# A change to a kernel

A Trainium2 kernel in raw Bass. Each change is traced through the code before it is run; then its result is given, and at the end why.

## The inputs

From the reference program:

~~~python
kernel_name = 'mk_rec_standalone_d1_rec_r8_160dc5'
~~~

The reference program's inputs, by name, type and shape:

~~~text
r_items: int32 [512, 50]
r_inputs: int32 [512, 50]
r_alias_inputs: int32 [512, 50]
L0_rec_item_features: float32 [12501, 128]
L0_rec_adj_row: int32 [150000]
L0_rec_adj_col: int32 [150000]
L0_rec_adj_val: float32 [150000]
L0_rec_emb: float32 [12501, 128]
L0_rec_w_1: float32 [256, 128]
L0_rec_w_2: float32 [128, 1]
L0_rec_glu1_w: float32 [128, 128]
L0_rec_glu1_b: float32 [128]
L0_rec_glu2_w: float32 [128, 128]
~~~

## The kernel

This version passes the check below. Parts that the changes do not touch are left out, as marked.

~~~python
from contextlib import ExitStack
import concourse.bass as bass
from concourse import mybir
ALU = mybir.AluOpType
ACT = mybir.ActivationFunctionType
AX_X = mybir.AxisListType.X
F32 = mybir.dt.float32
BF16 = mybir.dt.bfloat16
I32 = mybir.dt.int32
U8 = mybir.dt.uint8
P = 128
W_K = 12.0
EPS = 1e-12
LAYERS = 2
def ge(eng, sem, value):
    if isinstance(value, int) and value <= 0:
        return
    eng.wait_ge(sem, value)
def recommender_program(nc, items, inputs, alias, features, adj_row, adj_col, adj_val, emb,
                        w_1, w_2, glu1_w, glu1_b, glu2_w, out):
    B, L = items.shape
    N, D = emb.shape
    E = adj_row.shape[0]
    BT = B // P
    BUCKET = 256
    NB = -(-N // BUCKET)
    ROWS = NB * BUCKET
    COLS = E // P
    TAIL = E - COLS * P
    C = 8
    SG = 8
    GR = -(-(COLS + 1) // (C * SG))
    R = 4
    NK = -(-(SG * C * P + NB * (R - 1)) // (R * P))
    LC = NK * R
    Q = 4
    ECOLS = (GR * SG + Q) * C
    T = 24
    NT = -(-((E + GR * NB * (R - 1) + NB * (P - 1)) // P) // T) * T
    NST = NT // T
    FAR = float(2 ** 20)
    SR, PR = 8, 4
    assert NST % 2 == 0 and SG % Q == 0 and D == P and 0 < TAIL < P and T % SR == 0 and SR % PR == 0
    LOOP = 2 * min(NST // 2 - 1, L // 2, NB // 2)
    LG = 4
    NG = -(-L // LG)
    NR = 4
    NS = -(-N // 512)
    REM = N - (NS - 1) * 512
    assert 2 * NG >= NS
    TC = [T * (NST * n // 3) for n in range(4)]
    FITS = "a tile's offset is 256 times the buckets that begin at or before it, less one: 0 to ROWS - 256"
    assert T % 4 == 0 and max(TC[n + 1] - TC[n] for n in range(3)) <= 512
    with ExitStack() as ctx:
        def sb(name, shape, dt=F32):
            return ctx.enter_context(nc.sbuf_tensor(name, shape, dt))
        def sem(name):
            return ctx.enter_context(nc.semaphore(name))
        slots = nc.dram_tensor("sorted_edges", [NT * P // R, 2 * R], F32).ap()
        table1 = nc.dram_tensor("table1", [ROWS, D], F32).ap()
        combined = nc.dram_tensor("combined", [ROWS, D], F32).ap()
        acc = sb("acc", [P, ROWS])
        big = sb("big", [P, ROWS])
        ring = sb("ring", [P, 2 * L * D])
        at = [0]
        def carve(base, words, dt=F32):
            v = base[:, at[0]:at[0] + words]
            at[0] += words
            return v if dt == F32 else v.bitcast(dt)
        e_row = carve(big, ECOLS, I32)
        e_col = carve(big, ECOLS, I32)
        bkt_i = carve(big, ECOLS, I32)
        col_f = carve(big, ECOLS)
        e_val = carve(big, ECOLS)
        bkt = carve(big, ECOLS // 2, BF16)
        code = carve(big, ECOLS)
        at_c = big[:, 0:Q * C * 2 * LC].rearrange("p (h t w n) -> p h t w n", h=Q, t=C, w=2)
        assert Q * C * 2 * LC <= 4 * ECOLS
        block_at = carve(big, NK * P)
        iota_c = carve(big, LC * C // 2, BF16).rearrange("p (c t) -> p c t", t=C)
        hot_c = carve(big, Q * LC * C // 2, BF16).rearrange("p (h c t) -> p h c t", h=Q, t=C)
        assert at[0] <= ROWS
        at[0] = 0
        tile_iota = carve(ring, NT)
        tile_ge = carve(ring, NT // 2, BF16)
        oh1 = ring[:, at[0]:at[0] + Q * NB * C // 2].bitcast(BF16).rearrange("p (h b t) -> p h b t", h=Q, t=C)
        at_p = carve(ring, Q * C * P).rearrange("p (h t n) -> p h t n", h=Q, t=C)
        begun = carve(ring, NK * P)
        gofs = carve(ring, GR * NB).rearrange("p (g b) -> p g b", g=GR)
        delta = carve(ring, GR * (NB + 1)).rearrange("p (g b) -> p g b", g=GR)
        dstep = carve(ring, GR * (NB + 1)).rearrange("p (g b) -> p g b", g=GR)
        rank = carve(ring, NB * C).rearrange("p (b t) -> p b t", t=C)
        assert at[0] <= 2 * L * D
        sorted_rows = big[:, 0:-(-NT // P) * 2 * P].rearrange("p (m s w) -> p m s w", w=2, s=P)
        at[0] = 0
        m_lo = carve(ring, NT)
        m_val = carve(ring, NT)
        m_col = carve(ring, NT, I32)
        m_code = ring[:, at[0]:at[0] + NT].bitcast(I32)
        msg = carve(ring, 2 * T * D).rearrange("p (s d) -> p s d", d=D)
        onehot = carve(ring, SR * BUCKET).rearrange("p (s r) -> p s r", r=BUCKET)
        assert at[0] <= 2 * L * D
        at[0] = 0
        nh1 = carve(big, L * P)
        xT = carve(big, 2 * LG * P).rearrange("p (s n) -> p s n", s=2)
        ysum = carve(big, 2 * LG * P).rearrange("p (s n) -> p s n", s=2)
        nh2 = carve(big, 2 * LG * P).rearrange("p (s n) -> p s n", s=2)
        hsum = carve(big, 4 * D).rearrange("p (s d) -> p s d", s=4)
        hrow = carve(big, D)
        hsT = carve(big, P)
        bias2 = carve(big, P)
        beta = carve(big, L)
        sess = carve(big, 4 * D).rearrange("p (s d) -> p s d", s=4)
        selT = carve(big, P)
        junk = carve(big, D)
        rown = carve(big, 8)
        normed = carve(big, NR * 2 * D).rearrange("p (s q d) -> p s q d", s=NR, q=2)
        assert at[0] <= ROWS
        seq = ring[:, :].rearrange("p (h l d) -> p h l d", h=2, l=L)
        stage = sb("stage", [P, 4 * 512 * 2])
        ostage = stage[:, :].rearrange("p (s n) -> p s n", s=4)
        gnr = sb("gnr", [P, 2, 2, D])
# ... lines 123 to 138 left out
        picked = sb("picked", [P, NB])
        at[0] = 0
        counts = [carve(stage, GR * NB, dt).rearrange("p (g b) -> p g b", b=NB) for dt in (F32, I32, F32, F32)]
        gcnt, gpad_i, gpad, gcum = counts
# ... lines 143 to 148 left out
        iota_p = sb("iota_p", [P, P], BF16)
        moved = sb("moved", [P, LC, 2])
        mlo = sb("mlo", [P, 2 * T])
        mval = sb("mval", [P, 2 * T])
# ... lines 153 to 173 left out
        sidf = sb("sidf", [P, L, BT])
        sidi = sb("sidi", [P, L, BT], I32)
        junkl = sb("junkl", [P, BT, L])
        ssq = sb("ssq", [P, 2 * NB])
        ginv = sb("ginv", [P, 2 * NB])
        w1a = sb("w1a", [D, D])
        w1b = sb("w1b", [D, D])
        w2c = sb("w2c", [D, 1])
        g1 = sb("g1", [D, D])
        g2 = sb("g2", [D, D])
        g1T = sb("g1T", [D, D])
        g2T = sb("g2T", [D, D])
        b1c = sb("b1c", [D, 1])
        erow = sb("erow", [L, D])
        eT = sb("eT", [D, L])
        posb = sb("posb", [D, L])
        bank = [ctx.enter_context(nc.psum_tensor(f"bank{i}", [P, 512], F32)) for i in range(8)]
        def in_bank(bt, k, q):
            return bank[q + (2 * (k % 2) if bt == 0 else 0)]
        def octv(b):
            return bank[b][:, 0:NB * C].rearrange("p (b t) -> p b t", t=C)
        s_edge = sem("s_edge")
        s_sess = sem("s_sess")
        s_wts = sem("s_wts")
        s_cst = sem("s_cst")
        s_gate = sem("s_gate")
        s_init = sem("s_init")
        s_zero = sem("s_zero")
        s_v = sem("s_v")
        s_oh1 = sem("s_oh1")
        s_h = sem("s_h")
        s_red = sem("s_red")
        s_ls = sem("s_ls")
        s_lc = sem("s_lc")
        s_lcc = sem("s_lcc")
        s_tge = sem("s_tge")
        s_toff = sem("s_toff")
        s_oh = sem("s_oh")
        s_base = sem("s_base")
        s_rank = sem("s_rank")
        s_rel = sem("s_rel")
        s_hc = sem("s_hc")
        s_hp = sem("s_hp")
        s_val = sem("s_val")
        s_pm = sem("s_pm")
        s_bg = sem("s_bg")
        s_dst = sem("s_dst")
        s_to = sem("s_to")
        s_gev = sem("s_gev")
        s_sct = sem("s_sct")
        s_free = sem("s_free")
        s_mtr = sem("s_mtr")
        s_mtc = sem("s_mtc")
        s_mta = sem("s_mta")
        s_meta = sem("s_meta")
        s_mr = sem("s_mr")
        s_mrdy = sem("s_mrdy")
        s_iota = sem("s_iota")
        s_g = [sem(f"s_g{u}") for u in range(2 * T)]
        s_S = sem("s_S")
        s_mm = sem("s_mm")
        s_acc = sem("s_acc")
        s_t1 = sem("s_t1")
        s_t1a = sem("s_t1a")
        s_t1v = sem("s_t1v")
        s_t1w = sem("s_t1w")
        s_eld = sem("s_eld")
        s_fld = sem("s_fld")
        s_fz = sem("s_fz")
        s_ec = sem("s_ec")
        s_eT = sem("s_eT")
        s_ea = sem("s_ea")
        s_t2 = sem("s_t2")
        s_g2r = sem("s_g2r")
        s_ssq = sem("s_ssq")
        s_cmb = sem("s_cmb")
        s_cw = sem("s_cw")
        s_wT = sem("s_wT")
        s_wTc = sem("s_wTc")
        s_pos = sem("s_pos")
        s_posc = sem("s_posc")
        s_sqv = sem("s_sqv")
        s_nrm = sem("s_nrm")
        s_gi = sem("s_gi")
        s_gn = sem("s_gn")
        s_gnT = sem("s_gnT")
        s_gnc = sem("s_gnc")
        s_sid = sem("s_sid")
        s_sq = s_g[0:2 * NG]
# ... lines 263 to 285 left out
        GRP = 7
        assert NB % GRP == 0
        emb_full = N // P
        emb_rest = N - emb_full * P
# ... lines 290 to 339 left out
        def _(pool):
# ... lines 341 to 353 left out
            pool.iota(iota_p[:, :], [[R, P]], base=0, channel_multiplier=0,
                      allow_small_or_imprecise_dtypes=True).then_inc(s_cst, 1)
            pool.iota(iota_c[:, :, :], [[1, LC], [0, C]], base=0, channel_multiplier=0,
                      allow_small_or_imprecise_dtypes=True).then_inc(s_cst, 1)
            pool.iota(block_at[:, :], [[R, NK * P]], base=0, channel_multiplier=0,
# ... lines 359 to 366 left out
            def opened(n, waits):
                pool.wait_ge(s_gate, n + 1)
                for s, v in waits:
                    ge(pool, s, v)
                pool.tensor_tensor(gate[:, 0:1], gate[:, 1:2], gate[:, 1:2], ALU.add).then_inc(s_gate, 1)
            pool.sem_inc(s_free, 2)
            pool.wait_ge(s_zero, 16)
            with pool.Fori(0, GR) as g:
                opened(g, [(s_gev, g + 2), (s_to, g + 1)])
                for k in range(NK):
                    pool.indirect_dma_start(slots, bass.IndirectOffsetOnAxis(block_to[:, k:k + 1], 0),
                                            moved[:, k * R:(k + 1) * R, :].rearrange("p r w -> p (r w)"), None,
                                            bounds_check=NT * P // R - 1, oob_is_err=False).then_inc(s_sct, 16)
# ... lines 380 to 382 left out
            def gather_step(layer, source, c, h):
                opened(GR + NST * layer + c, [(s_mr, NST * layer + c + 1)])
                for u in range(T):
                    s = h * T + u
                    pool.indirect_dma_start(msg[:, s, :], None, source,
                                            bass.IndirectOffsetOnAxis(cring[:, s:s + 1], 0)).then_inc(s_g[s], 16)
            for layer, source in enumerate((emb, table1)):
                if layer:
                    pool.wait_ge(s_t1w, 16 * (NB // GRP))
                for c in range(2):
                    gather_step(layer, source, c, c)
                with pool.Fori(1, NST // 2) as i:
                    for h in range(2):
                        gather_step(layer, source, 2 * i + h, h)
            pool.wait_ge(s_cw, 16 * (NB // GRP))
            pool.wait_ge(s_sid, 1)
            for bt in range(BT):
                half = bt % 2
                if bt >= 2:
                    pool.wait_ge(s_ss, bt - 1)
                for l in range(L):
                    pool.indirect_dma_start(seq[:, half, l, :], None, combined,
                                            bass.IndirectOffsetOnAxis(sidi[:, l, bt:bt + 1], 0)
                                            ).then_inc(s_sq[half * NG + l // LG], 16)
        @block.scalar
        def _(act):
            for dst, src in ((it_i, items), (al_i, alias), (in_i, inputs)):
                act.dma_start(dst[:, :, :], src.rearrange("(b p) l -> p b l", p=P)).then_inc(s_sess, 16)
            act.dma_start(w1a[:, :], w_1[0:D, :]).then_inc(s_wts, 16)
            act.dma_start(w1b[:, :], w_1[D:2 * D, :]).then_inc(s_wts, 16)
            act.dma_start(w2c[:, :], w_2).then_inc(s_wts, 16)
            act.dma_start(g1[:, :], glu1_w).then_inc(s_wts, 16)
            act.dma_start(g2[:, :], glu2_w).then_inc(s_wts, 16)
            act.dma_start(b1c[:, :], glu1_b.rearrange("(p o) -> p o", o=1)).then_inc(s_wts, 16)
            act.dma_start(erow[:, :], emb[0:L, :]).then_inc(s_wts, 16)
            act.wait_ge(s_wT, 3)
            act.copy(g1T[:, :], bank[5][:, 0:D]).then_inc(s_wTc, 1)
            act.copy(g2T[:, :], bank[5][:, D:2 * D]).then_inc(s_wTc, 1)
            act.copy(eT[:, :], bank[5][:, 2 * D:2 * D + L]).then_inc(s_wTc, 1)
            act.wait_ge(s_pos, 1)
            act.copy(posb[:, :], bank[6][:, 0:L]).then_inc(s_posc, 1)
            def evacuate():
                act.copy(moved[:, :, :].rearrange("p c w -> p w c"),
                         bank[4][:, 0:2 * LC].rearrange("p (w c) -> p w c", w=2)).then_inc(s_gev, 1)
            act.wait_ge(s_init, 5)
            with act.Fori(0, GR) as g:
                for s in range(SG):
                    n, r = SG * g + s, s % Q
                    act.wait_ge(s_hc, n + 2)
                    act.wait_ge(s_pm, n + 1)
                    act.copy(idle[:, r:r + 1], ones[:, 0:1])
                    for t in range(C):
                        if s == 1 and t == C // 2:
                            act.wait_ge(s_pm, SG * g + 4)
                            act.wait_ge(s_free, g + 1)
                            evacuate()
                        for q, what in enumerate((code, e_val)):
                            last = act.activation(at_c[:, r, t, q, :], hot_c[:, r, :, t], ACT.Copy,
                                                  scale=what[:, bass.ds(n * C + t, 1)])
                        last.then_inc(s_val, 1)
            act.wait_ge(s_pm, SG * GR + 4)
            act.wait_ge(s_free, GR + 1)
            evacuate()
            for m in range(-(-NT // P)):
                w = min(P, NT - P * m)
                act.wait_ge(s_mtr, m + 1)
                act.copy(m_val[:, m * P:m * P + w], bank[2 + m % 2][:, 0:w]).then_inc(s_mta, 1)
            def fetch(layer, c, h):
                ge(act, s_mm, NT * layer + T * (c - 1))
                act.copy(mlo[:, h * T:(h + 1) * T], m_lo[:, bass.ds(c * T, T)])
                act.copy(mval[:, h * T:(h + 1) * T], m_val[:, bass.ds(c * T, T)])
                act.copy(cring[:, h * T:(h + 1) * T], m_col[:, bass.ds(c * T, T)]).then_inc(s_mr, 1)
            act.wait_ge(s_to, GR)
            act.copy(bank[7][:, 0:BUCKET], iota_r[:, :]).then_inc(s_iota, 1)
            act.wait_ge(s_mrdy, 1)
            act.wait_ge(s_mta, -(-NT // P))
            for c in range(2):
                fetch(0, c, c)
            with act.Fori(1, NST // 2) as i:
                for h in range(2):
                    fetch(0, 2 * i + h, h)
            for g in range(0, NB, 2):
                act.wait_ge(s_t1, g + 1)
                act.copy(big[:, 2 * D * g:2 * D * (g + 1)], bank[5][:, 0:2 * D]).then_inc(s_t1a, 1)
            for c in range(2):
                fetch(1, c, c)
            act.wait_ge(s_eld, 32)
            def emb_rows(c, h):
                act.wait_ge(s_eT, c + 1)
                act.copy(idle[:, h:h + 1], ones[:, 0:1])
                act.copy(gnr[:, h, :, :], big_rows[:, bass.ds(2 * c, 2), :]).then_inc(s_ec, 1)
            with act.Fori(0, LOOP // 2) as i:
                for h in range(2):
                    emb_rows(2 * i + h, h)
                    fetch(1, 2 * i + h + 2, h)
            for c in range(LOOP, max(NB, NST - 2)):
# ... lines 479 to 502 left out
            def tanh_step(bt, k):
                m, w = NG * bt + k, min(LG, L - LG * k)
                act.wait_ge(s_z, m + 1)
                ge(act, s_y, NG * (bt - 1) + k + 1)
                for j in range(w):
                    l = LG * k + j
                    last = act.activation(nh1[:, l * P:(l + 1) * P], in_bank(bt, k, 1)[:, j * P:(j + 1) * P],
                                          ACT.Tanh, bias=posb[:, L - 1 - l:L - l])
                last.then_inc(s_th, 1)
            def read_in(bt, k):
                if bt >= BT:
                    return
                m, w = NG * bt + k, min(LG, L - LG * k)
                if k < NG:
                    act.wait_ge(s_x, m + 1)
                    ge(act, s_z, m - 1)
                    act.copy(xT[:, m % 2, 0:w * P], in_bank(bt, k, 0)[:, 0:w * P]).then_inc(s_xc, 1)
                if k:
                    tanh_step(bt, k - 1)
# ... lines 522 to 542 left out
        def _(dve):
            dve.memset(e_row[:, COLS:ECOLS], -1).then_inc(s_init, 1)
            dve.memset(e_col[:, COLS:ECOLS], 0).then_inc(s_init, 1)
            dve.memset(e_val[:, COLS:ECOLS], 0.0).then_inc(s_init, 1)
            dve.memset(lstart[:, GR, :], 0.0).then_inc(s_init, 1)
            dve.memset(place_p[:, 1, :], 0.0)
# ... lines 549 to 551 left out
            def link(ins):
                chain[0] += 1
                ins.then_inc(s_v, 1)
                dve.wait_ge(s_v, chain[0])
# ... lines 556 to 558 left out
            link(dve.tensor_copy(bkt, bkt_i))
            dve.sem_inc(s_red, 1)
            dve.wait_ge(s_cst, 14)
            def count_step(n, q):
                dve.wait_ge(s_h, n + 1)
                dve.tensor_tensor(oh1[:, q, :, :], iota_bc[:, :, :],
                                  bkt[:, bass.ds(n * C, C)].unsqueeze(1).broadcast_to([P, NB, C]),
                                  ALU.is_equal).then_inc(s_oh1, 1)
            for q in range(Q):
                count_step(q, q)
            with dve.Fori(0, GR) as g:
                for s in range(SG):
                    count_step(SG * g + s + Q, s % Q)
                dve.wait_ge(s_h, SG * (g + 1) + Q)
                dve.tensor_reduce(gcnt[:, bass.ds(g, 1), :].rearrange("p o b -> p (o b)"), octv(4), AX_X, ALU.add
                                  ).then_inc(s_red, 1)
            dve.wait_ge(s_red, GR + 1)
            link(dve.tensor_scalar(gpad_i[:, :, :], gcnt[:, :, :], float(R - 1), None, ALU.add))
            link(dve.tensor_single_scalar(gpad_i[:, :, :], gpad_i[:, :, :], -R, ALU.bitwise_and))
            link(dve.tensor_copy(gpad[:, :, :], gpad_i[:, :, :]))
            for g in range(GR):
                last = dve.tensor_tensor_scan(gcum[:, g, :], ones[:, 0:NB], gpad[:, g, :], 0.0, ALU.mult, ALU.add)
            link(last)
            dve.tensor_copy(lstart[:, 0:GR, NB:NB + 1], gcum[:, :, NB - 1:NB])
            link(dve.tensor_tensor(lstart[:, 0:GR, 0:NB], gcum[:, :, :], gpad[:, :, :], ALU.subtract))
            link(dve.tensor_reduce(tot[:, :], gpad[:, :, :].rearrange("p g b -> p b g"), AX_X, ALU.add))
            link(dve.tensor_scalar(toti[:, :], tot[:, :], float(P - 1), None, ALU.add))
            link(dve.tensor_single_scalar(toti2[:, :], toti[:, :], P.bit_length() - 1, ALU.arith_shift_right))
            link(dve.tensor_copy(ntile[:, :], toti2[:, :]))
            link(dve.tensor_tensor_scan(cum[:, :], ones[:, 0:NB], ntile[:, :], 0.0, ALU.mult, ALU.add))
            link(dve.tensor_tensor(start[:, :], cum[:, :], ntile[:, :], ALU.subtract))
            link(dve.tensor_scalar(gofs[:, 0, :], start[:, :], float(P), None, ALU.mult))
            for g in range(1, GR):
                link(dve.tensor_tensor(gofs[:, g, :], gofs[:, g - 1, :], gpad[:, g - 1, :], ALU.add))
            dve.memset(delta[:, :, NB:NB + 1], FAR)
            link(dve.tensor_tensor(delta[:, :, 0:NB], gofs[:, :, :], lstart[:, 0:GR, 0:NB], ALU.subtract))
            link(dve.tensor_scalar(delta[:, :, :], delta[:, :, :], 1.0 / R, None, ALU.mult))
            dve.tensor_copy(dstep[:, :, 0:1], delta[:, :, 0:1])
            dve.tensor_tensor(dstep[:, :, 1:NB + 1], delta[:, :, 1:NB + 1], delta[:, :, 0:NB], ALU.subtract).then_inc(s_ls, 1)
            link(dve.tensor_tensor_reduce(picked[0:NB, :], start[0:NB, :], ident[0:NB, 0:NB], 1.0, 0.0,
                                          ALU.mult, ALU.add, startc[0:NB, :]))
            dve.tensor_scalar(tile_ge[0:NB, :], tile_iota[0:NB, :], startc[0:NB, 0:1], None, ALU.is_ge).then_inc(s_tge, 1)
            dve.wait_ge(s_lc, 1)
            dve.tensor_copy(lscol[:, :], bank[5][0:NB + 1, 0:GR])
            dve.tensor_copy(dscol[:, :], bank[5][0:NB + 1, GR:2 * GR]).then_inc(s_lcc, 1)
            dve.wait_ge(s_tge, 2)
            for n in range(3):
                a, b = TC[n], TC[n + 1]
                dve.tensor_scalar(tile_off[0:1, a:b], bank[5 + n][0:1, 0:b - a], -1.0, float(BUCKET),
                                  ALU.add, ALU.mult).then_inc(s_toff, 1)
            link(dve.tensor_single_scalar(bkt_i, e_row, BUCKET - 1, ALU.bitwise_and))
            link(dve.tensor_scalar(col_f, e_col, 0.0, float(N - 1), ALU.max, ALU.min))
            link(dve.scalar_tensor_tensor(code, col_f, float(BUCKET), bkt_i, ALU.mult, ALU.add))
            link(dve.scalar_tensor_tensor(code, bkt, 0.0, code, ALU.is_ge, ALU.mult))
            dve.memset(at_c[:, 2:4, :, :, :], 0.0).then_inc(s_init, 1)
            def build(n, h):
                dve.tensor_tensor(oh[:, h, :, :], iota_bc[:, :, :],
                                  bkt[:, bass.ds(n * C, C)].unsqueeze(1).broadcast_to([P, NB, C]),
                                  ALU.is_equal).then_inc(s_oh, 1)
            def hot_columns(n, r):
                dve.wait_ge(s_val, C * n + 1)
                dve.tensor_tensor(hot_c[:, r, :, :], iota_c[:, :, :],
                                  place_c[:, r % 2, :].unsqueeze(1).broadcast_to([P, LC, C]), ALU.is_equal).then_inc(s_hc, 1)
            def hot_partitions(n, r, part):
                t = slice(part * C // 2, (part + 1) * C // 2)
                if part == 0:
                    dve.wait_ge(s_pm, n + 1)
                dve.tensor_tensor(at_p[:, r, t, :], iota_p[:, :].unsqueeze(1).broadcast_to([P, C // 2, P]),
                                  place_p[:, r % 2, t].unsqueeze(2).broadcast_to([P, C // 2, P]),
                                  ALU.is_equal).then_inc(s_hp, 1)
            def sort_step(g, s, v):
                n, h = SG * g + s, s % 2
                dve.wait_ge(s_rank, n + 1)
                if s < SG - 1:
                    dve.tensor_tensor(base[:, 1 - h, :], base[:, h, :], bank[2 + h][:, 0:NB], ALU.add).then_inc(s_base, 1)
                else:
                    dve.tensor_copy(base[:, 1 - h, :], lstart[:, bass.ds(g + 1, 1), 0:NB].rearrange("p o b -> p (o b)")
                                    ).then_inc(s_base, 1)
                dve.tensor_tensor(rank[:, :, :], octv(h), oh[:, h, :, :], ALU.mult).then_inc(s_rel, 1)
                dve.wait_ge(s_v, v)
                hot_columns(n, (s - 1) % Q)
                dve.wait_ge(s_rel, n + 3)
                dve.tensor_reduce(posf[:, :], rank[:, :, :].rearrange("p b t -> p t b"), AX_X, ALU.add).then_inc(s_v, 1)
                hot_partitions(n, (s - 1) % Q, 0)
                dve.wait_ge(s_v, v + 1)
                dve.tensor_copy(posi[:, :], posf[:, :]).then_inc(s_v, 1)
                hot_partitions(n, (s - 1) % Q, 1)
                dve.wait_ge(s_v, v + 2)
                dve.tensor_single_scalar(place_i[:, 0, :], posi[:, :], (P - 1) * R, ALU.bitwise_and)
                dve.tensor_scalar(place_i[:, 1, :], posi[:, :], P.bit_length() - 1, -R,
                                  ALU.arith_shift_right, ALU.bitwise_and)
                dve.tensor_single_scalar(place_i[:, 2, :], posi[:, :], R - 1, ALU.bitwise_and).then_inc(s_v, 1)
                build(n + 2, h)
                dve.wait_ge(s_v, v + 3)
                dve.tensor_copy(place_p[:, h, :], place_i[:, 0, :])
                dve.tensor_tensor(place_c[:, h, :], place_i[:, 1, :], place_i[:, 2, :], ALU.add).then_inc(s_v, 1)
            def targets(g, part):
                if part == 0:
                    dve.tensor_copy(dsnow[:, :], dscol[:, bass.ds(g, 1)])
                    dve.tensor_scalar(begun[0:NB + 1, :], block_at[0:NB + 1, :], lscol[:, bass.ds(g, 1)], None,
                                      ALU.is_ge).then_inc(s_bg, 1)
                else:
                    dve.wait_ge(s_dst, g + 1)
                    dve.wait_ge(s_free, g + 2)
                    dve.tensor_tensor(block_to[:, :], bank[7][:, 0:NK], block_id[:, :], ALU.add).then_inc(s_to, 1)
            v0 = chain[0]
            dve.wait_ge(s_lcc, 1)
            dve.sem_inc(s_rel, 2)
            dve.tensor_copy(base[:, 0, :], lstart[:, 0, 0:NB]).then_inc(s_base, 1)
            build(0, 0)
            build(1, 1)
            dve.sem_inc(s_val, Q * C + 1)
            dve.sem_inc(s_hp, 2)
            with dve.Fori(0, GR) as g:
                for s in range(SG):
                    sort_step(g, s, v0 + 4 * (SG * g + s))
                    if s == 1:
                        targets(g, 0)
                    if s == SG - 1:
                        targets(g, 1)
            chain[0] = v0 + 4 * SG * GR
            dve.wait_ge(s_v, chain[0])
            hot_columns(SG * GR, Q - 1)
            hot_partitions(SG * GR, Q - 1, 0)
            hot_partitions(SG * GR, Q - 1, 1)
            for m in range(-(-NT // P)):
                w = min(P, NT - P * m)
                dve.wait_ge(s_mtr, m + 1)
                dve.tensor_copy(m_code[:, m * P:m * P + w], bank[m % 2][:, 0:w]).then_inc(s_mtc, 1)
            dve.wait_ge(s_mtc, -(-NT // P))
            dve.tensor_single_scalar(m_col, m_code, BUCKET.bit_length() - 1, ALU.arith_shift_right)
            link(dve.tensor_single_scalar(m_code, m_code, BUCKET - 1, ALU.bitwise_and))
            dve.tensor_copy(m_lo, m_code).then_inc(s_mrdy, 1)
            def one_hot(u):
                dve.tensor_scalar(onehot[:, u % SR, :], bank[7][:, 0:BUCKET], mlo[:, u:u + 1], mval[:, u:u + 1],
                                  ALU.is_equal, ALU.mult).then_inc(s_S, 1)
            def session_inputs():
                dve.wait_ge(s_sess, 48)
                dve.tensor_copy(al_f[:, :, :], al_i[:, :, :])
                link(dve.tensor_copy(it_f[:, :, :], it_i[:, :, :]))
                link(dve.tensor_scalar(it_n[:, :, :], it_f[:, :, :], 0.0, float(N), ALU.is_lt, ALU.mult))
                link(dve.tensor_tensor(it_f[:, :, :], it_f[:, :, :], it_n[:, :, :], ALU.add))
                link(dve.tensor_scalar(it_n[:, :, :], it_f[:, :, :], 0.0, float(N - 1), ALU.max, ALU.min))
                link(dve.tensor_scalar(mask[:, :, :], in_i[:, :, :], 0.0, None, ALU.not_equal))
                link(dve.tensor_reduce(mcnt[:, :], mask[:, :, :], AX_X, ALU.add))
                link(dve.reciprocal(mrec[:, :], mcnt[:, :]))
                for bt in range(BT):
                    link(dve.tensor_scalar(maskn[:, bt, :], mask[:, bt, :], mrec[:, bt:bt + 1], None, ALU.mult))
            def session_rows(l, v):
                dve.wait_ge(s_v, v + l)
                for bt in range(BT):
                    last = dve.scalar_tensor_tensor(junkl[:, bt, :], iota_l[:, :], al_f[:, bt, bass.ds(l, 1)],
                                                    it_n[:, bt, :], ALU.is_equal, ALU.mult,
                                                    accum_out=sidf[:, bass.ds(l, 1), bt])
                last.then_inc(s_v, 1)
            def add_embeddings(c, h):
                dve.wait_ge(s_eT, c + 3)
                dve.wait_ge(s_acc, NT + T * (c + 1) + 1)
                dve.tensor_tensor(acc[:, bass.ds(2 * D * c, 2 * D)], acc[:, bass.ds(2 * D * c, 2 * D)],
                                  bank[5 + h][:, 0:2 * D], ALU.add).then_inc(s_ea, 1)
            def round_step(layer, c, h, last=False):
                _, offs = nc.values_load_multi_w_load_instructions(
                    tile_off[:, bass.ds(c * T, T)], engines=[mybir.EngineType.DVE],
                    min_val=0, max_val=ROWS - BUCKET, skip_runtime_bounds_check_because=FITS)
                for u in range(T):
                    j = NT * layer + T * c + u
                    dve.wait_ge(s_mm, j + 1)
                    if not last or u + SR < T:
                        if u + SR == T:
                            dve.wait_ge(s_mr, NST * layer + c + 2)
# ... lines 729 to 731 left out
                    if layer and u == 0:
                        dve.wait_ge(s_ea, c + 2 if not isinstance(c, int) else min(c, NB) + 2)
                    dve.tensor_tensor(acc[:, bass.ds(off, BUCKET)], acc[:, bass.ds(off, BUCKET)],
                                      bank[u % PR][:, 0:BUCKET], ALU.add).then_inc(s_acc, 1)
                if layer == 0 and not (isinstance(c, int) and c >= L):
                    session_rows(c, v1)
                if layer == 1 and not (isinstance(c, int) and c >= NB):
                    add_embeddings(c, h)
            dve.sem_inc(s_acc, 1)
            dve.wait_ge(s_zero, 16)
            dve.wait_ge(s_iota, 1)
            for layer in range(LAYERS):
# ... lines 744 to 749 left out
                else:
                    dve.sem_inc(s_ea, 2)
                with dve.Fori(0, LOOP // 2) as i:
                    for h in range(2):
# ... lines 754 to 767 left out
            for g in range(NB):
                cols = slice(2 * D * g, 2 * D * (g + 1))
                dve.wait_ge(s_g2r, g + 1)
                dve.scalar_tensor_tensor(ring[:, cols], acc[:, cols], 1.0 / (LAYERS + 1), big[:, cols],
                                         ALU.mult, ALU.add).then_inc(s_cmb, 1)
            v2 = chain[0]
            dve.wait_ge(s_cmb, NB)
            for n in range(2 * (NB // 2)):
# ... lines 776 to 778 left out
                last = dve.tensor_tensor_reduce(hsum[:, n % 4, :], acc[:, cols], acc[:, cols],
                                                1.0 / (LAYERS + 1) ** 2, 0.0, ALU.mult, ALU.add,
                                                ssq[:, 2 * g + n % 2:2 * g + n % 2 + 1]).then_inc(s_v, 1)
                chain[0] += 1
            dve.wait_ge(s_v, chain[0])
            dve.sem_inc(s_sqv, 1)
            dve.wait_ge(s_nrm, 1)
            dve.tensor_scalar(ginv[:, :], ginv[:, :], EPS, None, ALU.max).then_inc(s_gi, 1)
            dve.wait_ge(s_gi, 1)
            dve.reciprocal(ginv[:, :], ginv[:, :]).then_inc(s_gi, 1)
            dve.wait_ge(s_gi, 2)
            dve.tensor_scalar(ginv2[:, :], ginv[:, :], 1.0 / (LAYERS + 1), None, ALU.mult).then_inc(s_gi, 1)
            for g in range(NB):
                dve.wait_ge(s_gnT, g + 1)
                dve.tensor_copy(acc[:, 2 * D * g:2 * D * (g + 1)], bank[5 + g % 2][:, 0:2 * D]).then_inc(s_gnc, 1)
            dve.wait_ge(s_cw, 16 * (NB // GRP))
            def read_in(bt, k):
# ... lines 796 to 799 left out
                for l in range(LG * k, min(L, LG * k + LG)):
                    if l >= 2:
                        dve.wait_ge(s_v, h_at[l - 2])
                        last = dve.scalar_tensor_tensor(hsum[:, l % 4, :], seq[:, bt % 2, l, :],
                                                        maskn[:, bt, l:l + 1], hsum[:, (l - 2) % 4, :],
                                                        ALU.mult, ALU.add)
                    else:
                        last = dve.tensor_scalar(hsum[:, l, :], seq[:, bt % 2, l, :], maskn[:, bt, l:l + 1],
                                                 None, ALU.mult)
                    last.then_inc(s_v, 1)
                    chain[0] += 1
# ... lines 811 to 817 left out
            def weigh(bt, k):
                m, w = NG * bt + k, min(LG, L - LG * k)
                dve.wait_ge(s_bt, m + 1)
                dve.tensor_tensor(beta[:, LG * k:LG * k + w], bank[(4, 7)[m % 2]][:, 0:w],
                                  mask[:, bt, LG * k:LG * k + w], ALU.mult).then_inc(s_bm, 1)
                dve.wait_ge(s_bm, m + 1)
                for l in range(LG * k, LG * k + w):
                    if l >= 2:
                        dve.wait_ge(s_v, e_at[l - 2])
                        last = dve.scalar_tensor_tensor(sess[:, l % 4, :], seq[:, bt % 2, l, :], beta[:, l:l + 1],
                                                        sess[:, (l - 2) % 4, :], ALU.mult, ALU.add)
                    else:
                        last = dve.tensor_scalar(sess[:, l, :], seq[:, bt % 2, l, :], beta[:, l:l + 1], None, ALU.mult)
                    last.then_inc(s_v, 1)
                    chain[0] += 1
# ... lines 833 to 836 left out
            for w in range(BT + 1):
# ... lines 838 to 843 left out
                for k in range(NG):
                    if w < BT:
# ... lines 846 to 848 left out
                        dve.tensor_tensor(ysum[:, m % 2, 0:n * P].rearrange("p (l n) -> p l n", n=P),
                                          bank[2 + m % 2][:, 0:n * P].rearrange("p (l n) -> p l n", n=P),
                                          bias2[:, :].unsqueeze(1).broadcast_to([P, n, P]), ALU.add).then_inc(s_ya, 1)
                    if w and k == 0:
                        dve.wait_ge(s_sT, w)
# ... lines 854 to 862 left out
                if w < BT:
# ... lines 864 to 866 left out
                    dve.wait_ge(s_ss, w + 1)
                    dve.tensor_tensor_reduce(sess[:, 0, :], junk[:, :], junk[:, :], 1.0, 0.0, ALU.mult, ALU.add,
                                             rown[:, 0:1]).then_inc(s_sn, 1)
                    dve.wait_ge(s_sn, 5 * w + 2)
# ... lines 871 to 873 left out
                    dve.wait_ge(s_sn, 5 * w + 4)
                    dve.tensor_scalar(sess[:, 1, :], junk[:, :], rown[:, 3:4], W_K, ALU.mult, ALU.mult).then_inc(s_sn, 1)
        @block.tensor
        def _(pe):
            pe.wait_ge(s_wts, 112)
            pe.wait_ge(s_cst, 14)
            pe.transpose(bank[5][:, 0:D], g1[:, :], ident[:, :]).then_inc(s_wT, 1)
            pe.transpose(bank[5][:, D:2 * D], g2[:, :], ident[:, :]).then_inc(s_wT, 1)
            pe.transpose(bank[5][:, 2 * D:2 * D + L], erow[:, :], ident[0:L, 0:L]).then_inc(s_wT, 1)
            pe.wait_ge(s_wTc, 3)
            pe.matmul(bank[6][:, 0:L], w1a[:, :], eT[:, :], start=True, stop=True).then_inc(s_pos, 1)
            pe.wait_ge(s_posc, 1)
            pe.sem_inc(s_h, Q)
            with pe.Fori(0, GR) as g:
                pe.wait_ge(s_red, g + 1)
                for s in range(SG):
                    pe.wait_ge(s_oh1, SG * g + s + 1)
                    pe.matmul(octv(4), onesb[:, :], oh1[:, s % Q, :, :], start=(s == 0), stop=(s == SG - 1)
                              ).then_inc(s_h, 1)
            pe.wait_ge(s_ls, 1)
            for g in range(GR):
                pe.matmul(bank[5][0:NB + 1, g:g + 1], lstart[0:1, g, :], ones[0:1, 0:1], start=True, stop=True)
                last = pe.matmul(bank[5][0:NB + 1, GR + g:GR + g + 1], dstep[0:1, g, :], ones[0:1, 0:1],
                                 start=True, stop=True)
            last.then_inc(s_lc, 1)
            pe.wait_ge(s_lcc, 1)
            pe.wait_ge(s_tge, 1)
            for n in range(3):
                a, b = TC[n], TC[n + 1]
                last = pe.matmul(bank[5 + n][0:1, 0:b - a], onesb[0:NB, 0:1], tile_ge[0:NB, a:b], start=True, stop=True)
            last.then_inc(s_tge, 1)
            pe.wait_ge(s_toff, 3)
            def rank_step(n, h):
                pe.wait_ge(s_oh, n + 1)
                pe.wait_ge(s_base, n + 1)
                pe.wait_ge(s_rel, n + 1)
                pe.matmul(octv(h), ones[0:1, 0:P], base[0:1, h, :].unsqueeze(2).broadcast_to([1, NB, C]),
                          start=True, stop=False, skip_group_check=True)
                pe.matmul(octv(h), lower[:, :], oh[:, h, :, :], start=False, stop=False, skip_group_check=True)
                for k in range(1, C):
                    pe.matmul(octv(h)[:, :, k:C], onesb[:, :], oh[:, h, :, 0:C - k], start=False, stop=(k == C - 1),
                              skip_group_check=True)
                for t in range(C):
                    last = pe.matmul(bank[2 + h][:, 0:NB], onesb[:, :], oh[:, h, :, t], start=(t == 0), stop=(t == C - 1))
                last.then_inc(s_rank, 1)
            def permute(n, s):
                r = (s - 2) % Q
                for t in range(C):
                    if t % (C // 2) == 0:
                        pe.wait_ge(s_hp, 2 * n + t // (C // 2) + 1)
                    pe.wait_ge(s_val, C * (n + 2) + t + 2)
                    last = pe.matmul(bank[4][:, 0:2 * LC], at_p[:, r, t, :],
                                     at_c[:, r, t, :, :].rearrange("p w c -> p (w c)"),
                                     start=(s == 2 and t == 0), stop=(s == 1 and t == C - 1),
                                     skip_group_check=True)
                last.then_inc(s_pm, 1)
            pe.wait_ge(s_init, 6)
            pe.matmul(bank[4][:, 0:2 * LC], at_p[:, 2, 0, :], at_c[:, 2, 0, :, :].rearrange("p w c -> p (w c)"),
                      start=True, stop=True)
            pe.sem_inc(s_pm, 2)
            rank_step(0, 0)
            with pe.Fori(0, GR) as g:
                for s in range(SG):
                    n, h = SG * g + s, s % 2
                    rank_step(n + 1, 1 - h)
                    if s == 2:
                        pe.wait_ge(s_gev, g + 1)
                    permute(n, s)
                    if s == 3:
                        pe.wait_ge(s_bg, g + 1)
                        for k in range(NK):
                            last = pe.matmul(bank[7][:, k:k + 1], begun[0:NB + 1, k * P:(k + 1) * P], dsnow[:, :],
                                             start=True, stop=True)
                        last.then_inc(s_dst, 1)
            permute(SG * GR, 0)
            permute(SG * GR + 1, 1)
            pe.wait_ge(s_meta, 32)
            pe.wait_ge(s_rel, 2 + SG * GR)
            for m in range(-(-NT // P)):
                w = min(P, NT - P * m)
                ge(pe, s_mtc, m - 1)
                ge(pe, s_mta, m - 1)
                for q in range(2):
                    last = pe.transpose(bank[2 * q + m % 2][:, 0:w], sorted_rows[0:w, m, :, q], ident[0:w, 0:w])
                last.then_inc(s_mtr, 1)
            def transpose_embeddings(c, h):
                pe.wait_ge(s_ec, c + 1)
                pe.wait_ge(s_ea, c + 1)
                for q in range(2):
                    last = pe.transpose(bank[5 + h][:, q * D:(q + 1) * D], gnr[:, h, q, :], ident[:, :])
                last.then_inc(s_eT, 1)
            def products(layer, c, it, h):
                for u in range(T):
                    j = NT * layer + T * c + u
                    pe.wait_ge(s_g[h * T + u], 16 * ((NST // 2) * layer + it + 1))
                    pe.wait_ge(s_S, j + 1)
                    ge(pe, s_acc, j + 2 - PR)
                    pe.matmul(bank[u % PR][:, 0:BUCKET], msg[:, h * T + u, :], onehot[:, u % SR, :],
                              start=True, stop=True).then_inc(s_mm, 1)
            for layer in range(LAYERS):
                if layer == 1:
                    pe.sem_inc(s_eT, 2)
                for c in range(2):
                    products(layer, c, 0, c)
# ... lines 978 to 1007 left out
            def first_product(bt, k):
                m, w = NG * bt + k, min(LG, L - LG * k)
                pe.wait_ge(s_xc, m + 1)
                ge(pe, s_th, m if bt else m - 1)
                pe.matmul(in_bank(bt, k, 1)[:, 0:w * P], w1b[:, :], xT[:, m % 2, 0:w * P], start=True, stop=True).then_inc(s_z, 1)
            def rows_in(bt, k):
                if bt >= BT:
                    return
                m, w = NG * bt + k, min(LG, L - LG * k)
                pe.wait_ge(s_sq[bt % 2 * NG + k], 16 * (NST + w * (bt // 2 + 1)))
                ge(pe, s_xc, m if bt else m - 1)
                for j in range(w):
                    last = pe.transpose(in_bank(bt, k, 0)[:, j * P:(j + 1) * P], seq[:, bt % 2, LG * k + j, :], ident[:, :])
                last.then_inc(s_x, 1)
            def read_out(bt, k):
                m, w = NG * bt + k, min(LG, L - LG * k)
                pe.wait_ge(s_sg, m + 1)
                ge(pe, s_bm, m - 1)
                for j in range(w):
                    last = pe.matmul(bank[(4, 7)[m % 2]][:, j:j + 1], nh2[:, m % 2, j * P:(j + 1) * P], w2c[:, :],
                                     start=True, stop=True)
                last.then_inc(s_bt, 1)
            def scores(bt, n):
                if bt < 0 or n >= NS:
                    return
                w = 512 if n < NS - 1 else REM
                if n % 2:
                    ge(pe, s_scv, (NS // 2) * bt + n // 2)
                else:
                    ge(pe, s_sca, (-(-NS // 2)) * bt + n // 2)
                pe.matmul(bank[5 + n % 2][:, 0:w], selT[:, :], acc[:, 512 * n:512 * n + w],
                          start=True, stop=True).then_inc(s_sc, 1)
# ... lines 1040 to 1078 left out
_INS = ["r_items", "r_inputs", "r_alias_inputs", "L0_rec_item_features", "L0_rec_adj_row", "L0_rec_adj_col",
        "L0_rec_adj_val", "L0_rec_emb", "L0_rec_w_1", "L0_rec_w_2", "L0_rec_glu1_w", "L0_rec_glu1_b", "L0_rec_glu2_w"]
def kernel(**inputs):
# ... lines 1082 to 1087 left out
    for name in _INS:
        a = _np.ascontiguousarray(inputs[name])
        arrays[f"in_{name}"] = a
        args.append(nc.dram_tensor(f"in_{name}", a.shape, _mybir.dt.from_np(a.dtype), kind="ExternalInput").ap())
    shape = (inputs["r_items"].shape[0], inputs["L0_rec_emb"].shape[0])
    args.append(nc.dram_tensor("scores", shape, _mybir.dt.float32, kind="ExternalOutput").ap())
# ... lines 1094 to 1097 left out
~~~

## The check

Each version is built for the chip and then run in the instruction-level simulator with its race detector on. The run must end, and the outputs must be finite and agree with the reference within bounds. A version can fail by a data race, a semaphore race, a deadlock, NaN or inf, wrong values, a read of memory that it has not written, or a refusal by the build. The simulator fills memory that was never written with NaN and refuses most reads of bytes that still belong to an earlier tile.

## Change 1, to the kernel above

~~~diff
--- before.py
+++ after.py
@@ -28,6 +28,7 @@
     COLS = E // P
     TAIL = E - COLS * P
     C = 8
+    CA = 6
     SG = 8
     GR = -(-(COLS + 1) // (C * SG))
     R = 4
@@ -71,11 +72,13 @@
         e_col = carve(big, ECOLS, I32)
         bkt_i = carve(big, ECOLS, I32)
         col_f = carve(big, ECOLS)
+        pay = at[0]
+        code = carve(big, ECOLS)
         e_val = carve(big, ECOLS)
         bkt = carve(big, ECOLS // 2, BF16)
-        code = carve(big, ECOLS)
         at_c = big[:, 0:Q * C * 2 * LC].rearrange("p (h t w n) -> p h t w n", h=Q, t=C, w=2)
-        assert Q * C * 2 * LC <= 4 * ECOLS
+        assert Q * C * 2 * LC <= 4 * ECOLS - C
+        before = big[:, pay - C:pay - C + 2 * ECOLS].rearrange("p (w e) -> p e w", w=2)
         block_at = carve(big, NK * P)
         iota_c = carve(big, LC * C // 2, BF16).rearrange("p (c t) -> p c t", t=C)
         hot_c = carve(big, Q * LC * C // 2, BF16).rearrange("p (h c t) -> p h c t", h=Q, t=C)
@@ -215,6 +218,7 @@
         s_hc = sem("s_hc")
         s_hp = sem("s_hp")
         s_val = sem("s_val")
+        s_valv = sem("s_valv")
         s_pm = sem("s_pm")
         s_bg = sem("s_bg")
         s_dst = sem("s_dst")
@@ -431,7 +435,7 @@
                     act.wait_ge(s_hc, n + 2)
                     act.wait_ge(s_pm, n + 1)
                     act.copy(idle[:, r:r + 1], ones[:, 0:1])
-                    for t in range(C):
+                    for t in range(CA):
                         if s == 1 and t == C // 2:
                             act.wait_ge(s_pm, SG * g + 4)
                             act.wait_ge(s_free, g + 1)
@@ -616,7 +620,7 @@
                                   bkt[:, bass.ds(n * C, C)].unsqueeze(1).broadcast_to([P, NB, C]),
                                   ALU.is_equal).then_inc(s_oh, 1)
             def hot_columns(n, r):
-                dve.wait_ge(s_val, C * n + 1)
+                dve.wait_ge(s_val, CA * n + 1)
                 dve.tensor_tensor(hot_c[:, r, :, :], iota_c[:, :, :],
                                   place_c[:, r % 2, :].unsqueeze(1).broadcast_to([P, LC, C]), ALU.is_equal).then_inc(s_hc, 1)
             def hot_partitions(n, r, part):
@@ -626,6 +630,12 @@
                 dve.tensor_tensor(at_p[:, r, t, :], iota_p[:, :].unsqueeze(1).broadcast_to([P, C // 2, P]),
                                   place_p[:, r % 2, t].unsqueeze(2).broadcast_to([P, C // 2, P]),
                                   ALU.is_equal).then_inc(s_hp, 1)
+            def last_columns(n, r):
+                dve.wait_ge(s_hc, n + 1)
+                dve.tensor_tensor(at_c[:, r, CA:C, :, :],
+                                  hot_c[:, r, :, CA:C].rearrange("p n t -> p t n").unsqueeze(2).broadcast_to([P, C - CA, 2, LC]),
+                                  before[:, bass.ds(n * C + CA, C - CA), :].unsqueeze(3).broadcast_to([P, C - CA, 2, LC]),
+                                  ALU.mult).then_inc(s_valv, 1)
             def sort_step(g, s, v):
                 n, h = SG * g + s, s % 2
                 dve.wait_ge(s_rank, n + 1)
@@ -643,6 +653,7 @@
                 dve.wait_ge(s_v, v + 1)
                 dve.tensor_copy(posi[:, :], posf[:, :]).then_inc(s_v, 1)
                 hot_partitions(n, (s - 1) % Q, 1)
+                last_columns(n, (s - 1) % Q)
                 dve.wait_ge(s_v, v + 2)
                 dve.tensor_single_scalar(place_i[:, 0, :], posi[:, :], (P - 1) * R, ALU.bitwise_and)
                 dve.tensor_scalar(place_i[:, 1, :], posi[:, :], P.bit_length() - 1, -R,
@@ -667,7 +678,8 @@
             dve.tensor_copy(base[:, 0, :], lstart[:, 0, 0:NB]).then_inc(s_base, 1)
             build(0, 0)
             build(1, 1)
-            dve.sem_inc(s_val, Q * C + 1)
+            dve.sem_inc(s_val, Q * CA + 1)
+            dve.sem_inc(s_valv, 2)
             dve.sem_inc(s_hp, 2)
             with dve.Fori(0, GR) as g:
                 for s in range(SG):
@@ -681,6 +693,7 @@
             hot_columns(SG * GR, Q - 1)
             hot_partitions(SG * GR, Q - 1, 0)
             hot_partitions(SG * GR, Q - 1, 1)
+            last_columns(SG * GR, Q - 1)
             for m in range(-(-NT // P)):
                 w = min(P, NT - P * m)
                 dve.wait_ge(s_mtr, m + 1)
@@ -921,7 +934,10 @@
                 for t in range(C):
                     if t % (C // 2) == 0:
                         pe.wait_ge(s_hp, 2 * n + t // (C // 2) + 1)
-                    pe.wait_ge(s_val, C * (n + 2) + t + 2)
+                    if t < CA:
+                        pe.wait_ge(s_val, CA * (n + 2) + t + 2)
+                    elif t == CA:
+                        pe.wait_ge(s_valv, n + 2)
                     last = pe.matmul(bank[4][:, 0:2 * LC], at_p[:, r, t, :],
                                      at_c[:, r, t, :, :].rearrange("p w c -> p (w c)"),
                                      start=(s == 2 and t == 0), stop=(s == 1 and t == C - 1),
~~~

### Trace

1. The diff, hunk by hunk.
- `CA = 6`: the number of the C = 8 columns per step that ScalarE still fills.
- `code` moves ahead of `e_val` in `big`. `pay` is the offset of `code`, the `at_c` assert tightens by C, and `before` is a view of `big` from `pay - C`.
- New semaphore `s_valv`.
- ScalarE loop: `range(C)` becomes `range(CA)`, so `s_val` gets 6 increments per step.
- `hot_columns` waits on `CA * n + 1`.
- New `last_columns(n, r)`: VectorE writes `at_c[:, r, 6:8]` from `hot_c` and `before`.
- `sort_step` calls it after `hot_partitions(..., 1)`, and the epilogue calls it once with n = SG*GR.
- Prefills: `s_val` gets Q*CA + 1 = 25 and `s_valv` gets 2.
- `permute` waits on `s_val` for t < 6 and on `s_valv >= n + 2` at t = 6.

2. Layout. Before `pay` come e_row, e_col, bkt_i and col_f, so `pay` = 4*ECOLS. Entry `before[x, w]` is word `pay - 8 + w*ECOLS + x`. With w = 0 this is `code[x - 8]`. With w = 1 it is `e_val[x - 8]`, since `e_val` now directly follows `code`. The carve sizes only change order, so `bkt`, `block_at`, `iota_c` and `hot_c` keep their offsets and the total is unchanged.

3. Does the tighter assert still hold? NK = ceil((8192 + 3*NB)/512). `octv` limits NB*8 to 512 columns, so NB is at most 64 and at least 7 by `NB % GRP == 0`; NK is 17 and LC is 68. `at_c` takes 64*68 = 4352 words. 4*ECOLS = 32*(8*GR + 4) = 256*GR + 128. The old assert demands GR >= 17, because 16 gives 4224. At GR = 17 the new bound is 4480 - 8 = 4472, and 4352 fits. Any shape that passed the old assert therefore passes the new one.

4. Which step's payload is used? ScalarE for step n uses `what[:, bass.ds(n * C + t, 1)]` after `s_hc >= n + 2`, so step n's one-hots come from `hot_columns(n + 1, ...)`. Call `last_columns(n, (s-1) % Q)` therefore needs step n - 1. It reads `before[n*8 + 6 ...]`, which is `code[(n-1)*8 + 6]` and the matching `e_val`. The slot is (n-1) % 4, the one ScalarE fills with r = s % Q for that step. In the epilogue, n = SG*GR and r = 3; SG % Q = 0 makes (SG*GR - 1) % 4 = 3. The highest entry read is SG*GR*8 + 7, below ECOLS = SG*GR*8 + 32.

5. What does n = 0 read? With w = 0 it reads the last two columns of `col_f`, and with w = 1 the last two of `code`. `col_f` there is the clamp of `memset(e_col[:, COLS:ECOLS], 0)`, hence 0. `at_c` ends below those words (step 3), so the memset and slot writes do not hit them. `code` there is finite: clamped column 0 times 256 plus `-1 & 255`, then multiplied by the `bkt >= 0` test. Both are written by linked instructions beforehand. The result goes to slot 3 columns 6 and 7, read by `permute(1)`. Its bank 4 sum is evacuated first, but the pool's first scatter waits `s_gev, g + 2` = 2, so that evacuation is not scattered. `permute(2)` restarts the bank with `start=(s == 2 and t == 0)`. The value is harmless; `hot_c` is an `is_equal` result, 0 or 1, whatever `place_c[:, 1]` holds initially (its initialisation is left out).

6. `s_val` arithmetic. The largest t is 5: `permute(n)` asks 6*(n+2) + 7 = 6n + 19. With prefill 25, n = 1 asks 25 and passes without ScalarE, as it did with 33 before. For n = 2, t = 0 it asks 26, the first ScalarE increment. For n = SG*GR + 1 it asks 25 + 6*SG*GR, exactly the full total. `hot_columns(4)` asks 25, and `hot_columns(5)` asks 31, all six of step 0, which last read slot 0. The counts agree.

7. `s_valv` arithmetic. `permute(0)` asks 2, the prefill. `permute(1)` asks 3, after `last_columns(0)`. `permute(2)` reads slot 0 and asks 4, after `last_columns(1)`, which fills slot 0. The last, n = SG*GR + 1, asks SG*GR + 3; the calls number SG*GR + 1 plus the prefill 2, an exact match. Only VectorE increments it, in queue order, so no other increment can satisfy the wait.

8. Is the overwrite of `at_c` safe? `last_columns(n)` overwrites slot (n-1) % 4, last read by `permute(n - 3)`. Just before it, `hot_partitions(n, ..., 0)` waits `s_pm >= n + 1`; less the prefill 2, permutes 0 to n - 2 are complete. This closes it with one to spare. The first use of slot 3 follows the `at_c[:, 2:4]` memset: PE's `wait_ge(s_init, 6)` precedes `rank_step(0, 0)`, and VectorE waits `s_rank`. Taking 6 as including that memset depends partly on increments among omitted lines. ScalarE writes t 0 to 5 and VectorE 6 to 7, disjoint bytes.

9. `hot_c` has a new VectorE reader. Is the read ordered after its write? The Trainium skill warns that a same-engine read after write needs a semaphore despite the drain. `dve.wait_ge(s_hc, n + 1)` means `hot_columns(0..n)` completed. For the overwrite, `hot_columns(n)` must follow `last_columns(n - 4)`. The preceding `sort_step` waited `s_pm >= n`, so `permute(n - 3)` finished, and that waited `s_valv >= n - 1`, covering calls 0 to n - 4. It closes exactly.

10. Is `e_val` ordered for VectorE, which now reads it? Its load is left out. The printed ScalarE program has no `s_edge` wait before reading it; its order arrives through `s_wT`, `s_pos`, `s_init`, `s_hc` and `s_pm`. All of these are VectorE's own knowledge or PE's, which PE passes on by `s_rank`; PE also waits `s_init, 6`. VectorE thus inherits whatever orders ScalarE's read.

11. Can a cycle arise? ScalarE at s = 1, t = 4 still evacuates, since 4 < CA. It waits for `permute(8g + 1)`, which needs `last_columns(0..8g)`. ScalarE already has `s_hc >= 8g + 3`, so VectorE has passed those calls in issue. `permute(8g + 1)` needs ScalarE only through step 8g - 1. `last_columns` adds only a wait on an earlier VectorE instruction. No cycle.

12. Operand legality. The output is [P, 2, 2, 68]; `hot_c` has steps 1, 0, 8; `before` has steps 1, ECOLS, 0. That is three free dims each. The Trainium skill's page on DVE scalar operands calls the tensor-tensor form three 3-D patterns, and its SBUF page has the partition count carried separately, so three fit. All operands are SBUF, starting at partition 0. Mixing bf16 and fp32 matches `rank = octv * oh`. Multiplying by 0 or 1 leaves payloads exact. The dynamic slice takes the same kind of expression as `bkt[:, bass.ds(n * C, C)]`.

13. Later reuse of `big`. The final evacuation waits `s_pm >= SG*GR + 4`, after PE saw every `s_valv`, so scatters, and reloads that follow them, come after the new reads. The reload's waits are in omitted lines.

14. Weighing: no fault is found. The riskiest access is `last_columns` writing a slot of `at_c`, closed by `dve.wait_ge(s_pm, n + 1)` on one side and `pe.wait_ge(s_valv, n + 2)` on the other. Remaining doubt lies in the 3-free-dim operand and unseen lines. The forecast is that it should pass.

Verdict before the run: it passes the check (chance of passing: 88 in 100).

### Result

The version passed the check. It also gave the right result on a Trainium2 chip.

## Why change 1 passed

A near version failed with a data race:

~~~text
RaceCondition: Single-core race (core 0)
READ(big) without proper synchronization with prior op WRITE(big) which is DVE instruction #2432, but this READ is only synchronized with DVE instructions through #2431.
Prior Instruction I-4395 : DVE TensorTensor out=[dt.float32@big_set+2992:[[12544, 128], [1, 272]]] in=[dt.bfloat16@big_set+22214:[[25088, 128], [1, 2], [0, 2], [8, 68]], dt.float32@big_set:R[DVE_tmp_4400][[12544, 128], [1, 2], [1248, 2], [0, 68]]] op=AluOpType.mult  update:S[s_valv]++1
[cut]
~~~

From that version to this one:

~~~diff
--- before.py
+++ after.py
@@ -938,5 +938,5 @@
                         pe.wait_ge(s_val, CA * (n + 2) + t + 2)
                     elif t == CA:
-                        pe.wait_ge(s_valv, n + 1)
+                        pe.wait_ge(s_valv, n + 2)
                     last = pe.matmul(bank[4][:, 0:2 * LC], at_p[:, r, t, :],
                                      at_c[:, r, t, :, :].rearrange("p w c -> p (w c)"),
~~~

The riskiest place is the handover of columns 6 and 7 of `at_c` from VectorE to TensorE. `permute(n, s)` reads slot `(s - 2) % Q`, and that slot is filled by `last_columns(n - 1, ...)`. With `dve.sem_inc(s_valv, 2)` as prefill, calls 0 to n-1 bring `s_valv` to n+2. `pe.wait_ge(s_valv, n + 2)` is therefore the exact count.

The near version waited for `n + 1`, which covers calls only up to n-2. Its message fits. The prior write is a VectorE multiply that updates `s_valv`, with output at `big` word 2992 = 2·1088 + 6·136, which is slot 2, column 6. The read is synchronized through #2431 while that write is #2432. The reading instruction is cut off, but the only line that differs is the wait before `permute`'s matmuls, so the reader is one of these. Inside the loop `rank_step(n + 1)` runs before `permute(n)` and waits for `s_base >= n + 2`, an increment that follows `last_columns(n - 1)` in VectorE's queue, so those reads are ordered in any case. The two permutes after the loop have no such wait, and `permute(SG * GR, 0)` reads slot 2, so it is the likely reader.

The exact wait also carries a second order: `hot_columns(n)` may overwrite `hot_c` because `permute(n - 3)` waited for `s_valv >= n - 1`, which covers `last_columns(n - 4)`. It is not the only carrier: `sort_step` n-3 waits on `s_v` for the last increment of step n-4, which follows `last_columns(n - 4)` in VectorE's queue.

The deciding rule comes from the code's counts and the message: a reader must be ordered after its own producer's write, and where only its wait on the producer's semaphore gives that order, the count must reach that producer's increment, with the prefill counted.

The trace in hindsight. The forecast was right. Step 7 decided it by counting through to the last permute, which "asks SG*GR + 3", one more than the near version's SG*GR + 2; its example `permute(2)` is also ordered by the `s_base` wait of `rank_step(3)`. Step 2 is false in saying `bkt` is among those that "keep their offsets". `bkt` moves from 5·ECOLS to 6·ECOLS, and only `block_at`, `iota_c` and `hot_c` stay. This is harmless, since every use goes through the name. The message's 1248 confirms ECOLS and gives GR = 19, and its operand steps match step 12. The passing run and the correct chip result settle the operand doubt. Steps 8, 10 and 13 rested partly on left-out lines (the `s_init` count, the `e_val` load, the reload); no failure appeared there.

To carry over. When part of a producer's work moves to another engine under a new prefilled semaphore, recount for one buffer slot which call fills it and check that the reader's threshold equals the prefill plus that call's ordinal. Check too which overwrite orders rest on the same wait.
